# A change to a kernel

A Trainium2 kernel in Tile for eight cores. Each change is traced through the code before it is run; then its result is given, and at the end why.

## The inputs

From the reference program:

~~~python
kernel_name = 'mk_sandwich_d1_jaxref_r4_53243c'
~~~

The reference program's inputs, by name, type and shape, before any split over the cores:

~~~text
L0_attn_x: bfloat16 [4, 1024, 512]
L0_attn_Wq: bfloat16 [512, 512]
L0_attn_Wk: bfloat16 [512, 512]
L0_attn_Wv: bfloat16 [512, 512]
L0_attn_Wo: bfloat16 [512, 512]
L0_ffn_gate_cp: bfloat16 [8134]
L0_ffn_up_cp: bfloat16 [8134]
L0_ffn_down_cp: bfloat16 [8134]
~~~

## The kernel

This version passes the check below.

~~~python
import numpy as np
HID, INTER = 512, 2048
NTOT = HID * INTER
NCTRL = int(NTOT / 128.9)
PAD = 2
RPAD = 78
CPW = NCTRL + PAD + RPAD
GT, DT = 6, 7
def _grid():
    t = np.linspace(0.0, NCTRL - 1.0, NTOT, dtype=np.float64)
    i = np.clip(np.floor(t).astype(np.int64), 0, NCTRL - 2)
    f = (t - i).astype(np.float32).astype(np.float64)
    return t, i, f
def _cubic(f):
    f2 = f * f
    f3 = f2 * f
    return 0.5 * np.stack([-f + 2 * f2 - f3, 2 - 5 * f2 + 3 * f3, f + 4 * f2 - 3 * f3, -f2 + f3], axis=-1)
def _lagrange(nodes, p):
    out = np.ones((len(p), len(nodes)))
    for n, x in enumerate(nodes):
        for m, y in enumerate(nodes):
            if m != n:
                out[:, n] *= (p - y) / (x - y)
    return out
def _nodes(l, r):
    cheb = np.cos((2 * np.arange(4) + 1) * np.pi / 8)[::-1]
    x = np.round((l + r - 1) / 2 + (r - 1 - l) / 2 * cheb / cheb[-1] * 0.97).astype(int)
    for k in range(1, 4):
        x[k] = max(x[k], x[k - 1] + 1)
    assert x[0] >= l and x[-1] < r, (l, r, x)
    return list(x)
def build():
    t, seg, f = _grid()
    seg2 = seg.reshape(INTER, 4, 128)
    f2 = f.reshape(INTER, 4, 128)
    step = (NCTRL - 1) / (NTOT - 1)
    u = (np.arange(INTER // 2) * 1024 * step) % 1.0
    order = np.argsort(u, kind="stable")
    pairs = [np.sort(order[128 * g : 128 * g + 128]) for g in range(8)]
    E = np.zeros((128, 8, 4, 32), np.float64)
    gstart = np.zeros((8, 128), np.int32)
    gtab = np.zeros((8, 128, GT, 32, 8), np.float32)
    off = np.array([4 * j + a for j in range(2) for a in range(4)])
    for g in range(8):
        ids = pairs[g]
        sg8 = seg2[2 * ids[:, None] + np.arange(2)].reshape(128, 8, 128)
        f8 = f2[2 * ids[:, None] + np.arange(2)].reshape(128, 8, 128)
        base = (sg8[:, :, 0] - off).min(1)
        gstart[g] = base - 1 + PAD
        for a in range(4):
            sg = sg8[:, a::4].reshape(256, 128)
            cuts = sorted(set(np.nonzero((np.diff(sg, axis=1) != 0).any(0))[0] + 1))
            edges = [0] + cuts + [128]
            sel = []
            for l, r in zip(edges[:-1], edges[1:]):
                nd = list(range(l, r)) if r - l <= 4 else _nodes(l, r)
                E[l:r, g, a, len(sel) : len(sel) + len(nd)] = _lagrange(nd, np.arange(l, r)) if r - l > 4 else np.eye(r - l)
                sel += nd
            assert len(sel) <= 32, len(sel)
            for j in range(2):
                w = _cubic(f8[:, 4 * j + a][:, sel])
                sh = sg8[:, 4 * j + a][:, sel] - base[:, None] - (4 * j + a)
                assert sh.min() >= 0 and sh.max() <= GT - 4, (g, a, sh.min(), sh.max())
                for k in range(128):
                    for s in range(len(sel)):
                        gtab[g, k, sh[k, s] : sh[k, s] + 4, s, 4 * j + a] = w[k, s]
    segd = seg.reshape(HID, 16, 128)
    td = t.reshape(HID, 16, 128)
    nodes = np.array([4.0, 41.0, 86.0, 123.0])
    dtab = np.zeros((128, DT, 8, 64), np.float32)
    s64 = segd[:, :, 0].reshape(128, 64)
    base = (s64 - np.arange(64)).min(1)
    dstart = (base - 1 + PAD).astype(np.int32)
    for c in range(64):
        tn = td[:, c % 16, 0].reshape(128, 4)[:, c // 16][:, None] + nodes[None] * step
        for ab in range(2):
            s = s64[:, c] + ab
            w = _cubic(tn - s[:, None])
            sh = s - base - c
            assert sh.min() >= 0 and sh.max() <= DT - 4, (sh.min(), sh.max())
            for p in range(128):
                dtab[p, sh[p] : sh[p] + 4, ab * 4 : ab * 4 + 4, c] = w[p].T
    LAB = np.zeros((8, 128, 2, 2, 128), np.float64)
    mask = np.zeros((8, 128, 2, 512), np.uint8)
    groups = []
    for r in range(8):
        for tl in range(2):
            ids = 2 * pairs[r] + tl
            groups.append(ids)
            L = _lagrange(nodes, (ids % 128).astype(float))
            for k, i in enumerate(ids):
                a = i // 128
                for ab in range(2):
                    LAB[r, 8 * a + 4 * ab : 8 * a + 4 * ab + 4, tl, ab, k] = L[k]
                mask[r, k, tl] = segd[:, a, i % 128] != segd[:, a, 0]
    return dict(E=E, gstart=gstart, gtab=gtab, dtab=dtab, dstart=dstart, LAB=LAB, mask=mask, groups=groups)
import functools
import ml_dtypes
from concourse import bass, mybir
from concourse.libnrt import (
    PhysicalAddress,
    get_dma_mask_from_physical,
    logical_to_physical_core_id,
)
BF = mybir.dt.bfloat16
F32 = mybir.dt.float32
U32 = mybir.dt.uint32
U8 = mybir.dt.uint8
ACT = mybir.ActivationFunctionType
ALU = mybir.AluOpType
AX = mybir.AxisListType
GROUPS = [list(range(8))]
EPS = 1e-5
Z_AHEAD = {3: (4, 6), 7: (8, 10), 11: (12, 14)}
@functools.cache
def core_address(node, logical):
    return PhysicalAddress.from_phys(logical_to_physical_core_id(logical, node, trn_type="TRN2"))
@functools.cache
def engine_mask(node, src, dst):
    phys = [logical_to_physical_core_id(c, node, trn_type="TRN2") for c in (src, dst)]
    return get_dma_mask_from_physical(*phys)
def input_shard_spec():
    return {
        "L0_attn_x": (("core_a", "core_b"), "hbm", None),
        "L0_attn_Wq": (None, "hbm"),
        "L0_attn_Wo": ("hbm", None),
    }
def kernel(tc, ins, outs):
    nc = tc.nc
    x, out = ins["L0_attn_x"], outs[0]
    T = build()
    b16 = lambda v: np.ascontiguousarray(v).astype(ml_dtypes.bfloat16)
    e_t = nc.inline_tensor(b16(T["E"].reshape(128, 1024)), name="tbl_e")
    g_t = nc.inline_tensor(b16(T["gtab"].reshape(8, 128, GT * 256)), name="tbl_g")
    d_t = nc.inline_tensor(b16(T["dtab"].reshape(128, DT * 512)), name="tbl_d")
    idx = np.stack([T["gstart"], T["gstart"], np.broadcast_to(T["dstart"], (8, 128))], axis=2)
    idx_t = nc.inline_tensor(np.ascontiguousarray(idx).astype(np.uint32), name="tbl_idx")
    lab_t = nc.inline_tensor(b16(T["LAB"].reshape(8, 16, 8, 512).transpose(0, 2, 1, 3).reshape(8, 128, 512)), name="tbl_lab")
    mask_t = nc.inline_tensor(T["mask"].reshape(8, 128, 1024), name="tbl_mask")
    id_t = nc.inline_tensor(b16(np.eye(128)), name="tbl_id")
    with (
        tc.tile_pool(name="const", bufs=1) as cpool,
        tc.tile_pool(name="work", bufs=3) as wp,
        tc.tile_pool(name="ps", bufs=8, space=bass.MemoryType.PSUM) as pp,
        tc.tile_pool(name="dram", bufs=1, space=bass.MemoryType.DRAM) as dp,
        tc.manual_schedule(),
    ):
        V, S, P, G, Q = nc.vector, nc.scalar, nc.tensor, nc.gpsimd, nc.sync
        def ps(shape=(128, 512), dt=F32):
            return pp.tile(list(shape), dt, tag="ps", name="ps")
        def sb(name, shape, dt=BF):
            return cpool.tile(list(shape), dt, name=name)
        def junk():
            return wp.tile([128, 512], BF, name="junk")[:]
        grecv = sb("grecv", [128, 1280])
        precv = sb("precv", [128, 4, 512])
        wc = sb("wc", [128, 8, 512])
        wd = [sb("wd%d" % t, [128, 8, 512]) for t in range(2)]
        every = [sb("every%d" % t, [128, 7, 512]) for t in range(2)]
        every += [sb("every%d" % k, [128, 7, 256]) for k in range(2, 6)]
        with tc.collective(replica_groups=GROUPS, shared_outs=[grecv[:], precv[:], wc[:], wd[0][:], wd[1][:]] + [e[:] for e in every], sems=16) as cc:
            body(**locals())
def body(nc, tc, cc, ins, x, out, cpool, wp, dp, V, S, P, G, Q, ps, sb, junk, grecv, precv, wc, wd, every,
         e_t, g_t, d_t, idx_t, lab_t, mask_t, id_t, **_):
    sem_g, sem_p, sem_w, sem_o = cc.sems[0:2], cc.sems[2:4], cc.sems[4:7], cc.sems[7:16]
    POOL, SP = mybir.EngineType.Pool, mybir.EngineType.SP
    def preload(f):
        S.activation(tiny[:], one[:], f)
    one = sb("one", [128, 1], F32)
    V.memset(one[:], 1.0)
    epst = sb("epst", [128, 1], F32)
    V.memset(epst[:], EPS)
    zt = sb("zt", [128, 512])
    V.memset(zt[:], 0.0)
    mhalf = sb("mhalf", [128, 1], F32)
    V.memset(mhalf[:], -0.5)
    ones = sb("ones", [128, 128], F32)
    V.memset(ones[:], 1.0)
    tiny = sb("tiny", [128, 1], F32)
    preload(ACT.Abs_reciprocal_sqrt)
    warm = ps()
    def warmup(n):
        for _ in range(n):
            P.matmul(warm[:], lhsT=zt[:, 0:128], rhs=zt[:], start=True, stop=True)
    xs = sb("xs", [128, 4, 512])
    xv = x[0].rearrange("(p t) e -> p t e", t=4)
    for t in range(4):
        Q.dma_start(out=xs[:, t], in_=xv[:, t])
    pid = S.partition_id()
    idx_s = sb("idx", [128, 3], U32)
    S.dma_start(out=idx_s[:], in_=idx_t[bass.ds(pid, 1)][0])
    cps = [ins["L0_ffn_%s_cp" % n] for n in ("gate", "up", "down")]
    cpd = [dp.tile([CPW, 1], BF, name="cpd%d" % m) for m in range(3)]
    def control(m):
        Q.dma_start(out=cpd[m][PAD : PAD + NCTRL, 0], in_=cps[m][:])
    ident = sb("ident", [128, 128])
    Q.dma_start(out=ident[:], in_=id_t[:])
    dtab = sb("dtab", [128, DT, 8, 64])
    dv = d_t[:].rearrange("p (m n q) -> p m n q", m=DT, n=8)
    Q.dma_start(out=dtab[:, 0:3], in_=dv[:, 0:3])
    control(2)
    control(0)
    wq = sb("wq", [128, 4, 256])
    Q.dma_start(out=wq[:], in_=ins["L0_attn_Wq"][:, :].rearrange("(t p) f -> p t f", p=128))
    control(1)
    Q.dma_start(out=dtab[:, 3:DT], in_=dv[:, 3:DT])
    wo = sb("wo", [128, 2, 512])
    Q.dma_start(out=wo[:], in_=ins["L0_attn_Wo"][:, :].rearrange("(t p) f -> p t f", p=128))
    for m in (2, 0, 1):
        G.dma_start(out=cpd[m][0:PAD, :], in_=cps[m][0:1].unsqueeze(0).to_broadcast([PAD, 1]))
        G.dma_start(out=cpd[m][PAD + NCTRL : CPW, :], in_=cps[m][NCTRL - 1 : NCTRL].unsqueeze(0).to_broadcast([RPAD, 1]))
    pids = Q.partition_id()
    warmup(9)
    dg = sb("dg", [128, 2, 16])
    dd = sb("dd", [128, 72])
    def gather(m):
        G.indirect_dma_start(
            out=dd[:, 0 : 64 + DT - 1] if m == 2 else dg[:, m, 0 : 8 + GT - 1], out_offset=None, in_=cpd[m][:],
            in_offset=bass.IndirectOffsetOnAxis(ap=idx_s[:, m : m + 1], axis=0))
    gather(2)
    gather(0)
    xn = sb("xn", [128, 4, 512])
    mv = sb("mv", [128, 4, 2], F32)
    rs = sb("rs", [128, 4], F32)
    gps = [ps() for _ in range(4)]
    xc = sb("xc", [128, 4, 512], F32)
    goff = [0, 512, 896, 1152]
    def gcols(buf, i):
        return buf[:, goff[i] : goff[i] + 512 - 128 * i]
    def ln1_stats(t):
        st = wp.tile([128, 6], F32, name="st")
        V.bn_stats(out=st[:], in_=xs[:, t])
        return st
    def ln1_aggr(t, st):
        V.bn_aggr(out=mv[:, t], in_=st[:])
        S.activation(rs[:, t : t + 1], mv[:, t, 1:2], ACT.Abs_reciprocal_sqrt, bias=epst[:])
    def ln1_apply(t):
        V.tensor_scalar(out=xn[:, t], in0=xs[:, t], scalar1=mv[:, t, 0:1], scalar2=rs[:, t : t + 1], op0=ALU.subtract, op1=ALU.mult)
    S.activation(junk(), xs[:, 1], ACT.Identity, scale=1 / 512, accum_out=mv[:, 1, 0:1])
    ln1_aggr(0, ln1_stats(0))
    st = ln1_stats(2)
    S.activation(junk(), xs[:, 1], ACT.Square, scale=-1.0, bias=mv[:, 1, 0:1], accum_out=mv[:, 1, 1:2])
    ln1_aggr(2, st)
    ln1_apply(0)
    S.activation(rs[:, 1:2], mv[:, 1, 1:2], ACT.Abs_reciprocal_sqrt, bias=epst[:], scale=1 / 512)
    st = ln1_stats(3)
    ln1_aggr(3, st)
    ln1_apply(2)
    ln1_apply(1)
    ln1_apply(3)
    def xcen(t):
        S.activation(xc[:, t], xs[:, t], ACT.Identity, scale=-1.0, bias=mv[:, t, 0:1])
    xcen(0)
    xcen(1)
    order = (0, 2, 1, 3)
    for t in order:
        for i in range(4):
            P.matmul(gps[i][:, 128 * i : 512], lhsT=xn[:, t, 128 * i : 128 * i + 128], rhs=xn[:, t, 128 * i : 512], start=(t == order[0]), stop=(t == order[3]))
    def evac(j, dst, src):
        if j % 2:
            V.tensor_copy(out=dst, in_=src)
        else:
            S.copy(out=dst, in_=src)
    def pair_send(sends):
        for arm in tc.SwitchCoreId([POOL], n=512):
            node, me = arm.node_id_4, arm.logical
            pa = core_address(node, me ^ 1)
            for dst, src, sem in sends:
                cc.remote_dma(dst, src, remote_sem=sem, pid=pa.pnc, routing_id=pa.rid, dma_engine_mask=engine_mask(node, me, me ^ 1))
        for dst, src, sem in sends:
            cc.wait_inc(sem, 16, acquire=[dst])
    def halves(t):
        return t[:, 0:2], t[:, 2:4]
    gsend = sb("gsend", [128, 1280])
    for i in range(4):
        evac(i, gcols(gsend, i), gps[i][:, 128 * i : 512])
    pair_send([(b[:, 0:896], a[:, 0:896], sem_g[0]) for a, b in ((gsend, grecv),)] + [(grecv[:, 896:1280], gsend[:, 896:1280], sem_g[1])])
    gather(1)
    var1 = sb("var1", [128, 1], F32)
    G.tensor_scalar(out=var1[:], in0=mv[:, 1, 1:2], scalar1=1 / 512, scalar2=EPS, op0=ALU.mult, op1=ALU.add)
    wv = sb("wv", [128, 4, 512])
    wk = sb("wk", [128, 4, 512])
    etab = sb("etab", [128, 8, 4, 32])
    lab = sb("lab", [128, 2, 2, 128])
    mask = sb("mask", [128, 2, 512], U8)
    gtab = sb("gtab", [128, GT, 32, 8])
    V.memset(wk[0:1, 0, 0:1], 0.0)
    Q.dma_start(out=wk[:], in_=ins["L0_attn_Wk"][:, :].rearrange("(t p) f -> p t f", p=128))
    Q.dma_start(out=gtab[:], in_=g_t[bass.ds(pids, 1)][0].rearrange("p (m s q) -> p m s q", m=GT, s=32))
    pc = sb("pc", [128, GT, 2, 32, 8])
    h1 = sb("h1", [128, 4, 512], F32)
    cacc = h1[:, 0].rearrange("p (w s q) -> p w s q", w=2, q=8)
    pd = sb("pd", [128, DT, 8, 64])
    dm = sb("dm", [128, 4, 8, 16])
    dacc = h1[:, 1].rearrange("p (n q) -> p n q", n=8)
    def d_product(m):
        V.tensor_tensor(out=pd[:, m], in0=dtab[:, m], in1=dd[:, m : m + 64].unsqueeze(1).to_broadcast([128, 8, 64]), op=ALU.mult)
    xT = sb("xT", [128, 4, 512])
    for t in range(4):
        tp = ps((128, 4, 128), BF)
        for c in range(4):
            P.transpose(tp[:, c], xn[:, t, 128 * c : 128 * c + 128], ident[:])
        evac(t == 1, xT[:, :, 128 * t : 128 * t + 128], tp[:])
    d_product(0)
    d_product(1)
    def lower(buf, k):
        for j in range(k):
            P.matmul(gps[k][:, 128 * j : 128 * j + 128], lhsT=gcols(buf, j)[:, 128 * (k - j) : 128 * (k - j) + 128], rhs=ident[:],
                     start=False, stop=buf is grecv, skip_group_check=True)
    for k in range(1, 4):
        lower(gsend, k)
    vT = sb("vT", [128, 4, 512])
    def v_mm(vp, j, ks):
        for k in ks:
            P.matmul(vp[:], lhsT=wv[:, k, 128 * j : 128 * j + 128], rhs=xT[:, k], start=(k == 0), stop=(k == 3))
    def vblock(j, e):
        vp = ps()
        v_mm(vp, j, range(4))
        if e is not None:
            evac(e, vT[:, j], vp[:])
        return vp
    gsb = sb("gsb", [128, 4, 512])
    for i in range(4):
        P.matmul(gps[i][:, 128 * i : 512], lhsT=ident[:], rhs=gcols(grecv, i), start=False, stop=True, skip_group_check=True)
        lower(grecv, i)
        evac(i, gsb[:, i], gps[i][:])
    V.memset(wv[0:1, 0, 0:1], 0.0)
    Q.dma_start(out=wv[:], in_=ins["L0_attn_Wv"][:, :].rearrange("(t p) f -> p t f", p=128))
    Q.dma_start(out=lab[:], in_=lab_t[bass.ds(pids, 1)][0].rearrange("p (t b i) -> p t b i", t=2, b=2))
    Q.dma_start(out=mask[:], in_=mask_t[bass.ds(pids, 1)][0].rearrange("p (t h) -> p t h", t=2))
    Q.dma_start(out=etab[:], in_=e_t[:].rearrange("p (g a s) -> p g a s", g=8, a=4))
    def d_add(m):
        G.tensor_tensor(out=dacc, in0=pd[:, 0] if m == 1 else dacc, in1=pd[:, m], op=ALU.add)
    d_add(1)
    for m in range(2, 5):
        d_product(m)
        d_add(m)
    preload(ACT.Exp)
    t1 = sb("t1", [128, 4, 256])
    tps = [ps((128, 256))[:] for _ in range(4)]
    def hybrid(js, kk, split, f):
        for k in range(split):
            for j in js:
                f(k, j)
        for j in js:
            for k in range(split, kk):
                f(k, j)
    hybrid(range(4), 4, 3, lambda k, j: P.matmul(tps[j], lhsT=gsb[:, k, 128 * j : 128 * j + 128], rhs=wq[:, k], start=(k == 0), stop=(k == 3)))
    for j in range(4):
        if j % 2:
            V.tensor_scalar(out=t1[:, j], in0=tps[j], scalar1=0.25, scalar2=None, op0=ALU.mult)
        else:
            S.activation(t1[:, j], tps[j], ACT.Copy, scale=0.25)
    for m in range(5, DT):
        d_product(m)
    d_add(5)
    def c_products(ms):
        for w, m in ((w, m) for m in ms for w in range(2)):
            V.tensor_tensor(out=pc[:, m, w], in0=gtab[:, m],
                            in1=dg[:, w, m : m + 8].unsqueeze(1).to_broadcast([128, 32, 8]), op=ALU.mult)
    cm = sb("cm", [128, 2, 8, 32])
    def c_add(m, e=G):
        e.tensor_tensor(out=cm[:].rearrange("p w q s -> p w s q") if m == GT - 1 else cacc, in0=pc[:, 0] if m == 1 else cacc, in1=pc[:, m], op=ALU.add)
    fold = lambda v: v.rearrange("p n (q a) -> p n q a", q=4)
    G.tensor_tensor(out=dm[:].rearrange("p q n a -> p n q a"), in0=fold(dacc), in1=fold(pd[:, DT - 1]), op=ALU.add)
    c_products(range(0, 2))
    c_add(1)
    so = [ps() for _ in range(2)]
    def s_mm(k, j):
        P.matmul(so[j][:], lhsT=t1[:, k, 128 * j : 128 * j + 128], rhs=wk[:, k], start=(k == 0), stop=(k == 3))
    hybrid(range(2), 4, 2, s_mm)
    wm = sb("wm", [128, 2], F32)
    for j in range(2):
        S.activation(junk(), wo[:, j], ACT.Identity, scale=1 / 512, accum_out=wm[:, j : j + 1])
    xcen(2)
    xcen(3)
    vp0 = vblock(0, None)
    at = sb("at", [128, 2, 512])
    wos = sb("wos", [128, 2, 512])
    nm = sb("nm", [128, 2], F32)
    sm = sb("sm", [128, 2], F32)
    for j in range(2):
        c = slice(j, j + 1)
        V.reduce_max(out=nm[:, c], in_=so[j][:], axis=AX.X, negate=True)
        S.activation(at[:, j], so[j][:], ACT.Exp, bias=nm[:, c], accum_out=sm[:, c])
    for j in range(2):
        c = slice(j, j + 1)
        V.reciprocal(out=sm[:, c], in_=sm[:, c])
        V.tensor_scalar(out=wos[:, j], in0=wo[:, j], scalar1=wm[:, c], scalar2=sm[:, c], op0=ALU.subtract, op1=ALU.mult)
    c_products(range(2, GT))
    c_add(2)
    preload(ACT.Abs_reciprocal_sqrt)
    vp1 = ps()
    v_mm(vp1, 1, range(2))
    pps = [ps() for _ in range(4)]
    def p_mm(k):
        for j in range(4):
            P.matmul(pps[j][:], lhsT=at[:, k, 128 * j : 128 * j + 128], rhs=wos[:, k], start=(k == 0), stop=(k == 1))
    p_mm(0)
    tpd = ps((128, 4, 128), BF)
    for k in range(4):
        P.transpose(tpd[:, k], dm[:, k].rearrange("p n a -> p (n a)"), ident[:])
    dcT = sb("dcT", [128, 128, 4])
    S.copy(out=dcT[:].rearrange("r p q -> r q p"), in_=tpd[:])
    p_mm(1)
    psend = sb("psend", [128, 4, 512])
    for i in range(4):
        evac(i, psend[:, i], pps[i][:])
    pair_send(list(zip(halves(precv), halves(psend), sem_p)))
    c_add(3, V)
    c_add(4)
    c_add(5)
    mine = sb("mine", [128, 3, 512])
    dsum = sb("dsum", [128, 2], F32)
    dsel = sb("dsel", [128, 2, 512])
    def lab_mm(t):
        pa, pb = ps(), ps()
        rhs = dcT[:].rearrange("r p q -> r (p q)")
        P.matmul(pa[:], lhsT=lab[:, t, 0], rhs=rhs, start=True, stop=True)
        P.matmul(pb[:], lhsT=lab[:, t, 1], rhs=rhs, start=True, stop=True)
        S.copy(out=dsel[:, t], in_=pa[:])
        return pb
    def select(t, pb):
        V.copy_predicated(out=dsel[:, t], mask=mask[:, t], data=pb[:])
        S.activation(junk(), dsel[:, t], ACT.Identity, scale=1 / 512, accum_out=dsum[:, t : t + 1])
    def centre(t):
        V.tensor_scalar(out=mine[:, 1 + t], in0=dsel[:, t], scalar1=dsum[:, t : t + 1], scalar2=None, op0=ALU.subtract)
    def spread(dst, src, sem):
        cc.remote_dma_broadcast_einops(dst[:], src, remote_sem=sem, repeat="R p f -> S p R f")
    S.copy(out=vT[:, 0], in_=vp0[:])
    pb0 = lab_mm(0)
    v_mm(vp1, 1, range(2, 4))
    evac(0, vT[:, 1], vp1[:])
    pb1 = lab_mm(1)
    select(0, pb0)
    vblock(2, 0)
    vblock(3, 0)
    pm = sb("pm", [128, 4, 512])
    def p_add(i):
        V.tensor_tensor(out=halves(pm)[i], in0=halves(psend)[i], in1=halves(precv)[i], op=ALU.add)
    p_add(0)
    centre(0)
    spread(wd[0], mine[:, 1], sem_w[0])
    p_add(1)
    V.copy_predicated(out=dsel[:, 1], mask=mask[:, 1], data=pb1[:])
    oo = [ps() for _ in range(4)]
    def o_mm(j, ks):
        for k in ks:
            P.matmul(oo[j][:], lhsT=vT[:, k, 128 * j : 128 * j + 128], rhs=pm[:, k], start=(k == 0), stop=(k == 3))
    o_mm(0, range(4))
    o_mm(1, range(2))
    tpc = ps((128, 4, 128), BF)
    for k in range(4):
        P.transpose(tpc[:, k], cm[:, k // 2, 4 * (k % 2) : 4 * (k % 2) + 4].rearrange("p q s -> p (q s)"), ident[:])
    V.tensor_copy(out=mine[:, 0], in_=tpc[:].rearrange("p a b -> p (a b)"))
    spread(wc, mine[:, 0], sem_w[1])
    o_mm(1, range(2, 4))
    o_mm(2, range(4))
    o_mm(3, range(2))
    hb = sb("hb", [128, 4, 512])
    xT2 = sb("xT2", [128, 4, 512])
    rb = sb("rb", [128, 2, 128], F32)
    diag = sb("diag", [128, 2, 128], F32)
    ss = sb("ss", [128, 28], F32)
    col = lambda k: ss[:, k : k + 1]
    M1, S1, B2, M2, R2, M3, R3 = 0, 4, 8, 12, 16, 20, 24
    def meansq(k, src):
        S.activation(junk()[:, 0 : src.shape[-1]], src, ACT.Square, scale=512**-0.5, accum_out=col(k))
    def root_pool(k, src, eps, power):
        G.tensor_scalar(out=col(k), in0=src, scalar1=eps, scalar2=1.0, op0=ALU.add, op1=ALU.mult)
        G.tensor_tensor(out=col(k), in0=col(k), in1=power[:], op=ALU.pow)
    hbf = [hb[:, 0], hb[:, 1]] + [sb("hb32%d" % t, [128, 512], F32)[:] for t in (2, 3)]
    def ln2_hb(t):
        V.scalar_tensor_tensor(out=hbf[t], in0=oo[t][:], scalar=col(S1 + t), in1=xc[:, t], op0=ALU.mult, op1=ALU.subtract)
    def ln2_t(t, e):
        tp = ps((128, 4, 128), BF)
        for c in range(4):
            P.transpose(tp[:, c], hb[:, t, 128 * c : 128 * c + 128], ident[:])
        if e is not None:
            (S.copy if e is S else V.tensor_copy)(out=xT2[:, :, 128 * t : 128 * t + 128], in_=tp[:])
        return tp
    def ln2_diag(t, e):
        e.tensor_scalar(out=diag[:, t], in0=ident[:], scalar1=col(R2 + t), scalar2=None, op0=ALU.mult)
    def ln2_rows(ts):
        rp = ps((128, len(ts), 128))
        for i, t in enumerate(ts):
            P.matmul(rp[:, i], lhsT=ones[:], rhs=diag[:, t], start=True, stop=True)
        return rp
    def ln2_rb(ts, rp):
        V.tensor_copy(out=rb[:, ts[0] : ts[0] + len(ts)], in_=rp[:])
    def residual(t):
        G.tensor_scalar(out=h1[:, t], in0=hbf[t], scalar1=mv[:, t, 0:1], scalar2=1.0, op0=ALU.add, op1=ALU.mult)
    def ln2_s1(t):
        meansq(M1 + t, oo[t][:])
        S.activation(col(S1 + t), col(M1 + t), ACT.Abs_reciprocal_sqrt, bias=epst[:])
    ln2_s1(0)
    S.activation(junk(), dsel[:, 1], ACT.Identity, scale=1 / 512, accum_out=dsum[:, 1:2])
    ln2_hb(0)
    centre(1)
    ln2_s1(1)
    cross = sb("cross", [128, 1], F32)
    G.tensor_scalar(out=col(B2 + 1), in0=col(S1 + 1), scalar1=col(S1 + 1), scalar2=col(M1 + 1), op0=ALU.mult, op1=ALU.mult)
    G.tensor_tensor(out=col(B2 + 1), in0=col(B2 + 1), in1=var1[:], op=ALU.add)
    spread(wd[1], mine[:, 2], sem_w[2])
    for dst, sem in zip((wd[0], wc, wd[1]), sem_w):
        cc.wait_inc(sem, 16, acquire=[dst[:]])
    V.scalar_tensor_tensor(out=junk(), in0=xc[:, 1], scalar=-2 / 512, in1=oo[1][:], op0=ALU.mult, op1=ALU.mult, accum_out=cross[:])
    meansq(M2, hb[:, 0])
    S.activation(col(R2), col(M2), ACT.Abs_reciprocal_sqrt, bias=epst[:])
    S.activation(col(R2 + 1), cross[:], ACT.Abs_reciprocal_sqrt, scale=col(S1 + 1), bias=col(B2 + 1))
    ln2_hb(1)
    ln2_t(0, S)
    o_mm(3, range(2, 4))
    tp1 = ln2_t(1, None)
    ln2_diag(0, V)
    ln2_diag(1, V)
    S.copy(out=xT2[:, :, 128:256], in_=tp1[:])
    preload(ACT.Silu)
    inter = sb("inter", [128, 16, 512])
    acc, left = {}, {}
    zs = {}
    def project(zp, g, cols):
        for i in range(2):
            for a in range(4):
                P.matmul(zp[32 * a : 32 * a + 32, i], lhsT=etab[:, g + i, a], rhs=xT2[:, a, cols], start=True, stop=True, tile_position=(0, 32 * a))
    def z_tile(n):
        z = wp.tile([128, 2, 256], BF, name="z")
        zs[n], zs[n + 1] = z[:, 0], z[:, 1]
        return z
    def z_first():
        z = z_tile(0)
        zps = [ps((128, 2, 128)) for _ in range(2)]
        rows = [ln2_rows((t,)) for t in range(2)]
        project(zps[0], 0, slice(0, 128))
        project(zps[1], 0, slice(128, 256))
        z2 = z_project((2,))
        ln2_rb((0,), rows[0])
        ln2_rb((1,), rows[1])
        V.tensor_tensor(out=z[:, :, 0:128], in0=zps[0][:], in1=rb[:, 0].unsqueeze(1).to_broadcast([128, 2, 128]), op=ALU.mult)
        V.tensor_tensor(out=z[:, :, 128:256], in0=zps[1][:], in1=rb[:, 1].unsqueeze(1).to_broadcast([128, 2, 128]), op=ALU.mult)
        return z2
    def z_project(ns):
        zps = [ps((128, 2, 256)) for _ in ns]
        for n, zp in zip(ns, zps):
            h, g = divmod(n, 8)
            project(zp, g, slice(256 * h, 256 * h + 256))
        return zps
    def z_more(ns, zps=None):
        for n, zp in zip(ns, zps or z_project(ns)):
            z = z_tile(n)
            if n < 8:
                V.tensor_tensor(out=z[:], in0=zp[:], in1=rb[:].rearrange("p t c -> p (t c)").unsqueeze(1).to_broadcast([128, 2, 256]), op=ALU.mult)
            else:
                evac(n // 2, z[:], zp[:])
    def gate_up(n):
        h, g = divmod(n, 8)
        cols = slice(256 * h, 256 * h + 256)
        for i in range(2):
            gu = ps((128, 2, 256))
            P.matmul(gu[:, 0], lhsT=wc[:, g, 128 * i : 128 * i + 128], rhs=zs[n], start=True, stop=True)
            P.matmul(gu[:, 1], lhsT=wc[:, g, 256 + 128 * i : 384 + 128 * i], rhs=zs[n], start=True, stop=True)
            sg = wp.tile([128, 256], BF, name="sg")
            S.activation(sg[:], gu[:, 0], ACT.Silu)
            V.tensor_tensor(out=inter[:, 2 * g + i, cols], in0=gu[:, 1], in1=sg[:], op=ALU.mult)
    def down(t, g, parities=(0, 1)):
        if t not in acc:
            acc[t] = ps()
            left[t] = 16
        for k in parities:
            P.matmul(acc[t][:], lhsT=inter[:, 2 * g + k, 128 * t : 128 * t + 128], rhs=wd[k][:, g], start=(left[t] == 16), stop=(left[t] == 1))
            left[t] -= 1
    ov = out[:, :, :].rearrange("b s e -> (b s) e").rearrange("(r p t) e -> t p r e", r=8, t=4)
    def finish_scale(t):
        meansq(M3 + t, acc[t][:])
        if t < 2:
            root_pool(R3 + t, col(M3 + t), EPS, mhalf)
        else:
            S.activation(col(R3 + t), col(M3 + t), ACT.Abs_reciprocal_sqrt, bias=epst[:])
    def deliver(own, t, parts, split=False):
        for arm in tc.SwitchCoreId([POOL, SP], n=512):
            node, me = arm.node_id_4, arm.logical
            first = me - me % 8
            pa = core_address(node, first)
            groups = [(1, 4), (4, 8)] if split else [(1, 8)]
            for k, cols, fin in parts:
                if own and me == first:
                    Q.dma_start(out=ov[t][:, 0, cols], in_=fin)
            for k, cols, fin in parts:
                sems = [sem_o[k], sem_o[k + 2 if k else 8]] if split else [sem_o[k]]
                if me == first:
                    for (lo, hi), sem in zip(groups, sems):
                        n = sum(bin(engine_mask(node, first + r, first)).count("1") for r in range(lo, hi))
                        cc.wait_inc(sem, n, acquire=[every[k][:, lo - 1 : hi - 1]])
                        Q.dma_start(out=ov[t][:, lo:hi, cols], in_=every[k][:, lo - 1 : hi - 1])
                else:
                    sem = sems[-1 if me % 8 >= 4 else 0]
                    cc.remote_dma(every[k][:, me % 8 - 1], fin, remote_sem=sem, pid=pa.pnc, routing_id=pa.rid,
                                  dma_engine_mask=engine_mask(node, me, first))
    def finish(t):
        fin = sb("fin%d" % t, [128, 512])
        V.scalar_tensor_tensor(out=fin[:], in0=acc[t][:], scalar=col(R3 + t), in1=h1[:, t], op0=ALU.mult, op1=ALU.add)
        deliver(True, t, [(t, slice(0, 512), fin[:])], t == 0)
    def finish_halves(t, halves_):
        parts = []
        for k in range(2):
            fin = sb("fin%d%d" % (t, k), [128, 256])
            cols = slice(256 * k, 256 * k + 256)
            V.scalar_tensor_tensor(out=fin[:], in0=halves_[k], scalar=col(R3 + t), in1=h1[:, t, cols], op0=ALU.mult, op1=ALU.add)
            if t == 2:
                S.dma_start(out=ov[t][:, 0, cols], in_=fin[:])
            parts.append((2 * t - 2 + k, cols, fin[:]))
        deliver(t == 3, t, parts, t == 3)
    def last_tile(early):
        halves_ = [ps((128, 256)) for _ in range(2)]
        for k in range(2):
            for i in range(16):
                if k == 0 and i == 0:
                    early()
                P.matmul(halves_[k][:], lhsT=inter[:, i, 384:512], rhs=wd[i % 2][:, i // 2, 256 * k : 256 * k + 256], start=(i == 0), stop=(i == 15))
            meansq(M3 + 3 * k, halves_[k][:])
            if k == 0:
                V.tensor_scalar(out=col(M3), in0=col(M3), scalar1=EPS, scalar2=None, op0=ALU.add)
        S.activation(col(R3 + 3), col(M3 + 3), ACT.Abs_reciprocal_sqrt, bias=col(M3))
        finish_halves(3, [h_[:] for h_ in halves_])
    z_more((2,), z_first())
    for n in range(16):
        if n in (3, 4):
            ln2_hb(n - 1)
        if n in (3, 4):
            t = n - 1
            meansq(M2 + t, hbf[t])
            root_pool(R2 + t, col(M2 + t), EPS, mhalf)
            G.tensor_scalar(out=hb[:, t], in0=hbf[t], scalar1=col(R2 + t), scalar2=1.0, op0=ALU.mult, op1=ALU.mult)
        if n in (6, 7, 8, 9):
            residual(n - 6)
        if n in Z_AHEAD:
            z_more(Z_AHEAD[n])
        gate_up(n)
        if n < 2:
            meansq(M1 + 2 + n, oo[2 + n][:])
            root_pool(S1 + 2 + n, col(M1 + 2 + n), EPS, mhalf)
        if n in (5, 6):
            ln2_t(n - 3, S)
        for t in range(2):
            if n in (1, 2):
                down(t, n - 1, (0,))
            if n == 3:
                down(t, 0, (1,))
                down(t, 1, (1,))
            if 4 <= n <= 9:
                down(t, n - 2)
        if n >= 10:
            down(2, n - 10)
        if n in (10, 11):
            finish_scale(n - 10)
        if n in (11, 13):
            finish(n // 2 - 5)
    down(2, 6)
    def early():
        down(2, 7)
        preload(ACT.Abs_reciprocal_sqrt)
        finish_scale(2)
        finish_halves(2, [acc[2][:, 0:256], acc[2][:, 256:512]])
    last_tile(early)
~~~

## The check

Each version is built for the chip and then run in the instruction-level simulator with its race detector on. The run must end, and the outputs must be finite and agree with the reference within bounds. A version can fail by a data race, a semaphore race, a deadlock, NaN or inf, wrong values, a read of memory that it has not written, or a refusal by the build. The simulator fills memory that was never written with NaN and refuses most reads of bytes that still belong to an earlier tile. Tile gives a tile its slot at its first write; tiles of one tag take their slots in the order in which the code first writes them, while other ready work may be reordered; a deadlock over slots is found when the kernel is built.

## Change 1, to the kernel above

~~~diff
--- before.py
+++ after.py
@@ -111,7 +111,7 @@
 AX = mybir.AxisListType
 GROUPS = [list(range(8))]
 EPS = 1e-5
-Z_AHEAD = {3: (4, 6), 7: (8, 10), 11: (12, 14)}
+Z_AHEAD = {3: (4, 6), 7: (8, 10, 12, 14)}
 @functools.cache
 def core_address(node, logical):
     return PhysicalAddress.from_phys(logical_to_physical_core_id(logical, node, trn_type="TRN2"))
~~~

### Trace

1. The diff has one hunk. `Z_AHEAD` loses key 11, and key 7 becomes `(8, 10, 12, 14)`. At n = 7, `z_more` therefore makes four z tiles (tag "z" in `wp`, `bufs=3`) from four `ps` tiles (tag "ps", `bufs=8`). At n = 11 nothing is made. No semaphore, shape or table index changes.

2. First question: is every projected input ready at n = 7? `project` reads `xT2[:, a, cols]`, and for n >= 8 `h` is 1, so the columns are 256:512. They are written by `if n in (5, 6): ln2_t(n - 3, S)`, for t = 2 and 3, before n = 7. `etab[:, g + i, a]` gets g = 0, 2, 4, 6, so its index ends at 7. The reads are written and in bounds, and this suspicion closes.

3. Next, names in `zs`. `z_tile(n)` sets `zs[n]` and `zs[n + 1]`; the new call sets 8 through 15, and `gate_up` reads `zs[8]` to `zs[15]`. No needed key is missing or overwritten. The operands are as before: `evac(n // 2, z[:], zp[:])` gives S, V, S, V for n = 8, 10, 12, 14, each a copy from PSUM to SBUF.

4. Slots of tag "z", by hand. Tile 0 takes slot 0 in `z_first`, tile 2 takes slot 1. At n = 3, tile 4 takes slot 2 and tile 6 takes slot 0; tile 0 was last read by `gate_up(1)`, earlier in the code. At n = 7, before `gate_up(7)`, tile 8 takes slot 1 (tile 2, last read by `gate_up(3)`) and tile 10 takes slot 2 (tile 4, last read by `gate_up(5)`). These two are free.

5. Tile 12 needs slot 0, held by tile 6. Its second half is `zs[7]`, read by `gate_up(7)`, which stands after `z_more(Z_AHEAD[n])`. So the S copy into tile 12 waits for matmuls written later. Can those matmuls run without S? On P the four projections come first, then `gate_up(7)`. PSUM then holds acc[0], acc[1], up to four `zps` and two `gu`: 8 tiles. These matmuls need only `wc` and `zs[7]`, so P can get through them. Taken alone, with each engine keeping its own order, tile 12 is late but not stuck.

6. Tile 14 needs the next slot to come free, that of tile 8. Tile 8 holds `zs[8]` and `zs[9]`, last read by the i = 1 matmuls of `gate_up(9)`. The copy into tile 14 is `evac(7, ...)`, so it is on V, ahead of `V.tensor_tensor(out=inter[:, 2 * g + i, cols], in0=gu[:, 1], in1=sg[:], ...)` of `gate_up(7)`. With V keeping its written order, a waiting copy holds back every later V instruction.

7. Can P reach the end of `gate_up(9)` while V waits? The intervening `down(t, 5)` and `down(t, 6)` read products of `gate_up(5)` and `gate_up(6)`, whose V instructions precede the copies; they do not block. PSUM, with V held: acc[0] and acc[1] are 2, the `zps` for tile 14 is 1 (its reader is the held copy), `gu` of n = 7 is 2, of n = 8 is 2, and of n = 9 is 2. That is 9 tiles for 8 slots. A `gu` slot is released only after the V multiply reads `gu[:, 1]`.

8. So the second `gu` of `gate_up(9)` waits for a V multiply of `gate_up(7)`; that multiply waits behind the tile 14 copy; the copy waits for the matmuls that write that second `gu`. The cycle is closed. S also stalls: tag "sg" has 3 slots, also released by V, so the fourth Silu output waits.

9. Could reordering open it? If the multiplies of `gate_up(7)` were moved ahead of the tile 14 copy on V, the cycle would vanish. The kernel opens `tc.manual_schedule()` and its loop is interleaved by hand, which speaks for written order. The printed lines do not show how that mode issues, so a small doubt remains. If the whole program is taken strictly in written order, tile 12 is already stuck at step 5.

10. Remaining place: the removal at n = 11 leaves no wait without its partner, since tiles 12 and 14 are only read from n = 12 on.

11. Weighing: inputs, bounds and operands are sound, and slot waits guard the old data, so wrong values or races are unlikely. The finding is four z tiles wanted over three slots before the readers of tiles 6 and 8. The forecast is a deadlock over slots, expected when the kernel is built.

Verdict before the run: it deadlocks (chance of passing: 8 in 100).

### Result

The version deadlocked.

~~~text
concourse.bass_interp.DeadlockException: Deadlock detected!
Tile z_2832 (needed by I-2833, InstTensorCopy from kernel.py::261) is waiting for a slot of tag 'z' (without tag= or offset=, a tile's tag is its name) of pool 'work' (bufs=3); all of that tag's slots are held by z_2826, z_2828, z_2830.
Tile sg_2860 (needed by I-2861, InstActivation from kernel.py::563) is waiting for a slot of tag 'sg' (without tag= or offset=, a tile's tag is its name) of pool 'work' (bufs=3); all of that tag's slots are held by sg_2837, sg_2843, sg_2854.
Tile ps_2874 (needed by I-2875, InstMatmult from kernel.py::560) is waiting for a slot of tag 'ps' (without tag= or offset=, a tile's tag is its name) of pool 'ps' (bufs=8); all of that tag's slots are held by ps_2660, ps_2662, ps_2793, ps_2834, ps_2840, ps_2851, ps_2857, ps_2868.
If the tiles on a line above must be live at the same time, raise bufs= for their tag or give some of them another tag.
Core 0, ins I-2839, InstTensorTensor from kernel.py::564 deadlocked waiting for instruction I-2833, InstTensorCopy from kernel.py::261 to start in instruction I-2839
Core 0, ins I-2845, InstTensorTensor from kernel.py::564 deadlocked waiting for instruction I-2839, InstTensorTensor from kernel.py::564 to start in instruction I-2845
Core 0, ins I-2856, InstTensorTensor from kernel.py::564 deadlocked waiting for instruction I-2845, InstTensorTensor from kernel.py::564 to start in instruction I-2856
Core 0, ins I-2862, InstTensorTensor from kernel.py::564 deadlocked waiting for instruction I-2861, InstActivation from kernel.py::563 to complete in instruction I-2862
Core 0, ins I-2872, InstActivation from kernel.py::563 deadlocked waiting for instruction I-2861, InstActivation from kernel.py::563 to start in instruction I-2872
Core 0, ins I-2873, InstTensorTensor from kernel.py::564 deadlocked waiting for instruction I-2872, InstActivation from kernel.py::563 to complete in instruction I-2873
[cut]
~~~

## Trying a fix

Steps 6 to 8 found it: z_2832 is tile 14, held off by z_2826, z_2828 and z_2830; ps_2874 is the second gu of gate_up(9). Tiles 12 and 14 need storage outside tag z; xT, last read by vblock(3, 0), supplies two 512-column blocks.

~~~diff
--- before.py
+++ after.py
@@ -525,5 +525,5 @@
                 P.matmul(zp[32 * a : 32 * a + 32, i], lhsT=etab[:, g + i, a], rhs=xT2[:, a, cols], start=True, stop=True, tile_position=(0, 32 * a))
     def z_tile(n):
-        z = wp.tile([128, 2, 256], BF, name="z")
+        z = wp.tile([128, 2, 256], BF, name="z") if n < 12 else xT[:, n // 2 - 6].rearrange("p (i c) -> p i c", i=2)
         zs[n], zs[n + 1] = z[:, 0], z[:, 1]
         return z
~~~

Tag z now serves only tiles 0 to 10; tiles 8 and 10 reuse slots whose readers are already written. Tiles 12 and 14 take xT[:, 0] and xT[:, 1], dead since the v matmuls, so neither S nor V waits on later work. PSUM holds two acc and four zps, leaving two slots for gu until the copies release more. No SBUF is added. The remaining risk is indexing a rearranged view with z[:]. Chance of passing: 91 in 100.

The patched version passed the check.

The run confirms the patched version against the check; it was not run on a chip. The patch cures the fault and keeps all four z tiles at n = 7; it ties `xT` to a second use. "Tiles 12 and 14 need storage outside tag z" is too strong: by step 5 tile 12 was late, not stuck. Moving tile 14 alone was not tried. The indexing risk did not come true.

## Why change 1 failed

The rule comes from code and message: a slot is reused only after its tile's last reader, and V keeps its order. A copy that waits for a slot therefore must not stand on V ahead of the multiplies through which that slot's last readers get their PSUM. Before the change tiles 12 and 14 came at n = 11, after `gate_up(7)` and `gate_up(9)`, the last readers of the slots they took.

On a chip. The build stops while the instructions are being ordered, so no program exists and nothing reaches a chip.

On a chip. The build stops while the instructions are being ordered, so no program exists and nothing reaches a chip.

The trace in hindsight. The forecast was right, and steps 6 to 8 decided it. Step 8's stalled "fourth Silu output" is sg_2860. Step 5's view of tile 12 as "late but not stuck" is borne out: z_2830, the tile made just before z_2832 and so tile 12, holds a slot. Step 9 rested on unseen scheduling; the message settles that doubt, since I-2839 waits for I-2833 to start, so the multiplies were not moved ahead of the copy. The trace named no second fault, and the patched version showed none.

To carry over. When tile writes are hoisted ahead of a loop's consumers, find for each new tile the last reader of the slot it takes, then check whether that reader can run while the waiting copy holds its in-order queue, counting the PSUM slots that queue would release.
